# A change to a kernel

A Trainium2 kernel in raw Bass. Each change is traced through the code before it is run; then its result is given, and at the end why.

## The inputs

From the reference program:

~~~python
kernel_name = 'mk_gnn_ffn_d1_gnn_r8_df4d04'
~~~

The reference program's inputs, by name, type and shape:

~~~text
x: float32 [12500, 256]
src: int32 [200000]
dst: int32 [200000]
L0_gnn_W1: float32 [256, 256]
L0_gnn_b1: float32 [256]
L0_gnn_W2: float32 [256, 256]
L0_gnn_b2: float32 [256]
L0_gnn_W3: float32 [256, 256]
L0_gnn_b3: float32 [256]
L0_ffn_W_gat: float32 [256, 16]
L0_ffn_att_src: float32 [4, 4]
L0_ffn_att_dst: float32 [4, 4]
L0_ffn_b_gat: float32 [16]
L0_ffn_ln_gamma: float32 [16]
L0_ffn_ln_beta: float32 [16]
L0_ffn_W1: float32 [4, 256, 512]
L0_ffn_b1: float32 [4, 512]
L0_ffn_W2: float32 [4, 512, 256]
L0_ffn_b2: float32 [4, 256]
L0_ffn_edge_index: int32 [2, 131072]
~~~

## The kernel

This version passes the check below. Parts that the changes do not touch are left out, as marked.

~~~python
from contextlib import ExitStack
import concourse.bass as bass
from concourse import mybir
ALU = mybir.AluOpType
ACT = mybir.ActivationFunctionType
F32 = mybir.dt.float32
BF16 = mybir.dt.bfloat16
I32 = mybir.dt.int32
AX = mybir.AxisListType
P = 128
U = 16
SRC_BITS = 14
# ... lines 13 to 21 left out
        self.eng, self.sem, self.n = eng, sem, 0
# ... lines 23 to 26 left out
def build(nc, x, src, dst, gnn_w, gnn_b, w_gat, att_src, att_dst, b_gat, ln_gamma, ln_beta,
          ew1, eb1, ew2, eb2, edges2, out):
    N, D = x.shape
    NB = -(-N // P)
    TAIL = N - (NB - 1) * P
    KD = D // P
    NE, _, HID = ew1.shape
    KH = HID // P
    HE = w_gat.shape[1]
    NH = HE // NE
    GW = HE + 2 * NH
    RW = HE + 2 * NH
    CH = HE + NH
    E1, E2 = src.shape[0], edges2.shape[1]
# ... lines 41 to 44 left out
    PAIRS = NB // 2
# ... lines 46 to 49 left out
    gat_table = nc.dram_tensor("attention_table", (NB * P, GW), F32).ap()
# ... lines 51 to 53 left out
    sums_dram = nc.dram_tensor("running_features_of_edges", (E1P + 2 * P, D), F32).ap()
    first_dram = nc.dram_tensor("target_scores_at_first_edges", (E2 + NB * P, NH), F32).ap()
# ... lines 56 to 58 left out
    with ExitStack() as ctx:
        def sb(name, shape, dt=F32):
            return ctx.enter_context(nc.sbuf_tensor(name, shape, dt))
        phase_sems = []
        def sem(name):
            s = nc.alloc_semaphore(name=name)
            phase_sems.append(s)
            return s
        def end_phase():
            with nc.Block() as block:
                @block.gpsimd
                def _(pool):
                    for s in phase_sems:
                        pool.sem_clear(s)
            for s in phase_sems:
                nc.release_semaphore(s)
            phase_sems.clear()
        ps = ctx.enter_context(nc.psum_tensor("ps", [P, 8, 512], F32))
# ... lines 77 to 87 left out
        take1 = sb("last_edge_of_gnn_node", [P, NB], I32)
# ... lines 89 to 99 left out
        HG = sb("HG", [P, NB, GW])
# ... lines 101 to 109 left out
        eb1_sb = sb("eb1_sb", [P, NE * KH])
# ... lines 111 to 113 left out
        s_held = ctx.enter_context(nc.semaphore("held"))
# ... lines 115 to 133 left out
        s_w = sem("weights_loaded")
# ... lines 135 to 184 left out
        def sort_keys(dve, link, keys, C, upper, bits, flips, t, s_turn, s_back, first=0):
# ... lines 186 to 221 left out
        def turn_keys(pe, keys, C, s_turn, s_back, first=0):
# ... lines 223 to 237 left out
        class SecondGraph:
# ... lines 239 to 267 left out
            def on_sync(self, sp):
                sp.dma_start(self.dst_i, edges2[1].rearrange("(p c) -> p c", p=P)).then_inc(self.s_in, 16)
                sp.dma_start(self.src_i, edges2[0].rearrange("(p c) -> p c", p=P)).then_inc(self.s_in, 16)
                sp.dma_start(first_dram[0:E2].rearrange("(p a b) f -> p a (b f)", p=P, a=32),
                             zeros[:].unsqueeze(1).broadcast_to([P, 32, P])).then_inc(self.s_z, 16)
                sp.dma_start(run_dram[E2:E2 + P], zeros[:, 0:RW]).then_inc(self.s_z, 16)
            def on_tensor(self, pe):
                count_hots(pe, P, COLS2 // U, ps[:, 5, 0:NB], self.s_hot, self.s_used, self.s_cnt)
                turn_keys(pe, self.keys, COLS2, self.s_turn, self.s_back, 4)
                pe.wait_ge(self.s_sh, 1)
                nc.tensor.matmul(ps[:, 4, 0:1], self.down, self.one[5], start=True, stop=True).then_inc(self.s_shd, 1)
                pe.wait_ge(self.s_sh, 2)
                nc.tensor.matmul(ps[:, 4, 1:2], self.up, self.one[1], start=True, stop=True).then_inc(self.s_shd, 1)
                pe.wait_ge(self.s_cc, 1)
                nc.tensor.matmul(ps[:, 6, 0:NB], ones[:], self.cnt, start=True, stop=True)
                nc.tensor.matmul(ps[:, 6, NB:2 * NB], lower[:], self.cnt, start=True, stop=True).then_inc(self.s_pre, 1)
            def on_vector(self, dve):
# ... lines 285 to 334 left out
                prev, cont, nxt, nof, firstf, last, fixable, tt0, tt1, tt2, tt3, _ = self.one
# ... lines 336 to 395 left out
        PER = NB // CHUNKS
# ... lines 397 to 406 left out
        def order_and_normalise(src_ap, dst_ap):
# ... lines 408 to 428 left out
            prev, cont, nxt, nof, firstf, last, fixable, tt0, tt1, breaks, whole = one
            assert at[0] <= second.dump_at
            spare = onehot[:].rearrange("p a u m -> p (a u m)")
# ... lines 432 to 444 left out
            assert o + NB <= CK // 2 <= second.column_at and PADDED // 2 <= COLS2
            o = second.column_at + COLS2
            number = free[:, o:o + NB].bitcast(I32)
            assert o + NB <= NB * GW
            found = spare[:, 0:NB * SEARCH].bitcast(I32).rearrange("p (b s) -> p b s", s=SEARCH)
            less = spare[:, CK:CK + (PER + 1) * SEARCH].rearrange("p (b s) -> p b s", s=SEARCH)
            assert NB * SEARCH <= CK and CK + (PER + 1) * SEARCH <= 2 * U * P
            (s_pad, s_in, s_src, s_d, s_all, s_brk, s_turn, s_back, s_sorted, s_kept, s_keyed, s_hot, s_free, s_cnt, s_cc,
             s_pre, s_sh, s_shd, s_sq, s_z, s_col, s_d2, s_d3, s_st, s_ag, s_sqr, s_ready, s_tw, s_put, s_blk, s_blkn,
# ... lines 454 to 460 left out
            s_found = [ctx.enter_context(nc.semaphore(f"blocks_in{c}")) for c in range(CHUNKS)]
            s_t0 = [sem("normalised_by_dve"), sem("normalised_by_act")]
            s_xc = [sem(f"x_in_chunk{c}") for c in range(CHUNKS)]
            def load_x(sp, c):
                b0, b1 = c * PER, min((c + 1) * PER, NB - 1)
                sp.dma_start(acc[:, b0 * D:b1 * D].rearrange("p (b f) -> p b f", f=D),
                             x[b0 * P:b1 * P].rearrange("(b p) f -> p b f", p=P)).then_inc(s_xc[c], 16)
            with nc.Block() as block:
                @block.sync
                def _(sp):
                    sp.wait_ge(s_pad, 1)
                    most = P - 16
                    def edges(to, v, s_to):
                        for p0, p1 in ((0, most), (most, P - 1)):
                            sp.dma_start(to[p0:p1], v[p0 * C:p1 * C].rearrange("(p c) -> p c", c=C)).then_inc(s_to, 16)
                        sp.dma_start(to[P - 1:P, 0:REST1], v[(P - 1) * C:E1].rearrange("(p c) -> p c", p=1)).then_inc(s_to, 16)
                    edges(dst_i, dst_ap, s_in)
                    sp.dma_start(follow_i[0:P - 2], dst_ap[C:(P - 1) * C].rearrange("(p c) -> p c", c=C)[:, 0:1], allow_slow_non_contiguous=True).then_inc(s_in, 16)
                    sp.dma_start(follow_i[P - 2:P - 1], dst_ap[(P - 1) * C:(P - 1) * C + 1].rearrange("(p c) -> p c", p=1)).then_inc(s_in, 16)
                    sp.wait_ge(s_pad, 2)
                    edges(src_i, src_ap, s_src)
                    load_x(sp, 0)
                    sp.wait_ge(s_src, 48)
                @block.gpsimd
                def _(pool):
# ... lines 486 to 502 left out
                    nc.gpsimd.iota(second.dump, pattern=[[P, NB]], base=E2, channel_multiplier=1,
# ... lines 504 to 508 left out
                @block.vector
                def _(dve):
                    link = Chain(dve, s_d)
                    nc.vector.memset(dst_i[3 * P // 4:P, REST1:C], N)
                    nc.vector.memset(follow_i, N).then_inc(s_pad, 1)
                    nc.vector.memset(src_i[3 * P // 4:P, REST1:C], 0).then_inc(s_pad, 1)
                    nc.vector.memset(acc[:, (NB - 1) * D:NB * D], 0.0)
                    dve.wait_ge(s_iota, 1)
                    nc.vector.tensor_copy(iota_rep, iota[:].unsqueeze(2).broadcast_to([P, P, U]))
                    nc.vector.memset(down, 0.0)
                    nc.vector.memset(wrap, 0.0)
                    link(nc.vector.memset(up, 0.0))
                    dve.wait_ge(s_c, 1)
                    nc.vector.tensor_copy(down[:, 1:P], ident[:, 0:P - 1])
                    nc.vector.tensor_copy(up[:, 0:P - 1], ident[:, 1:P])
                    nc.vector.tensor_copy(wrap[:, P - 1:P], ident[:, 0:1])
                    dve.wait_ge(s_in, 80)
                    nc.vector.tensor_tensor(rises[:, 0:C - 1], dst_i[:, 0:C - 1], dst_i[:, 1:C], ALU.is_gt)
                    link(nc.vector.tensor_tensor(rises[:, C - 1:C], dst_i[:, C - 1:C], follow_i, ALU.is_gt))
                    link(nc.vector.tensor_reduce(breaks, rises, AX.X, ALU.add))
                    dve.sem_inc(s_all, 1)
                    dve.wait_ge(s_brk, 1)
                    link(nc.vector.tensor_scalar(breaks, ps[:, 0, 0:1], 1.0, None, ALU.min))
                    link(nc.vector.tensor_copy(unsorted_i[:], breaks))
                @block.tensor
                def _(pe):
                    pe.wait_ge(s_c, 1)
                    pe.wait_ge(s_all, 1)
                    nc.tensor.matmul(ps[:, 0, 0:1], ones[:], breaks, start=True, stop=True).then_inc(s_brk, 1)
# ... lines 538 to 541 left out
            with nc.Block() as block:
                @block.sync
                def _(sp):
                    def run():
                        sp.wait_ge(s_sorted, 1)
                        sp.dma_start(key_dram.rearrange("(p c) -> p c", p=P), sorted_in(keys, CK).bitcast(I32)).then_inc(s_kept, 16)
                        sp.wait_ge(s_kept, 16)
                        sp.dma_start(dst_i, key_dram[0:E1P].rearrange("(p c) -> p c", p=P)).then_inc(s_keyed, 16)
                    general(sp, run)
                @block.vector
                def _(dve):
                    def run():
                        link = Chain(dve, s_d2)
                        partition_bits(link, pi, bits_i, bits, flips)
                        link(nc.vector.tensor_scalar(dst_i, dst_i, SRC_BITS, None, ALU.logical_shift_left))
                        link(nc.vector.tensor_tensor(dst_i, src_i, dst_i, ALU.bitwise_or))
                        nc.vector.memset(keys[0].bitcast(I32)[:, C:CK], KEY_BASE | (1 << 2 * SRC_BITS) - 1)
                        link(nc.vector.tensor_scalar(keys[0].bitcast(I32)[:, 0:C], dst_i, KEY_BASE, None, ALU.bitwise_or))
                        for _ in sort_keys(dve, link, keys, CK, upper, bits, flips, t2, s_turn, s_back):
                            pass
                        dve.sem_inc(s_sorted, 1)
                        dve.wait_ge(s_keyed, 16)
                        link(nc.vector.tensor_scalar(src_i, dst_i, (1 << SRC_BITS) - 1, None, ALU.bitwise_and))
                        link(nc.vector.tensor_scalar(dst_i, dst_i, SRC_BITS, None, ALU.logical_shift_right))
                        link(nc.vector.tensor_scalar(dst_i, dst_i, (1 << SRC_BITS) - 1, None, ALU.bitwise_and))
                    general(dve, run)
                @block.tensor
                def _(pe):
                    general(pe, lambda: turn_keys(pe, keys, CK, s_turn, s_back))
# ... lines 571 to 573 left out
            with nc.Block() as block:
                @block.sync
                def _(sp):
                    for c in range(1, CHUNKS):
                        load_x(sp, c)
                    sp.dma_start(acc[0:TAIL, (NB - 1) * D:NB * D], x[(NB - 1) * P:N]).then_inc(s_xc[CHUNKS - 1], 16)
                    for j in range(2):
                        sp.dma_start(sums_dram[E1P + j * P:E1P + (j + 1) * P].rearrange("p (a f) -> p a f", f=P),
                                     zeros[:].unsqueeze(1).broadcast_to([P, D // P, P])).then_inc(s_z, 16)
                    for i in range(3):
                        sp.dma_start(gw_sb[:, i], gnn_w[i].rearrange("(k p) n -> p k n", p=P)).then_inc(s_w, 16)
                        sp.dma_start(gb_sb[:, i], gnn_b[i].rearrange("(a n) -> a n", a=1).broadcast_to([P, D])).then_inc(s_w, 16)
                    sp.dma_start(wg_sb[:, :, 0:HE], w_gat.rearrange("(k p) n -> p k n", p=P)).then_inc(s_w, 16)
# ... lines 587 to 592 stand in the diff
                            sp.wait_ge(s, sum(b < end for b in mine))
# ... lines 594 to 600 stand in the diff
                def _(pool):
                    pool.wait_ge(s_put, 16)
                    pool.wait_ge(s_blk, 1)
                    for c in range(CHUNKS):
                        for b in range(bounds[c], bounds[c + 1]):
                            nc.gpsimd.indirect_dma_start(
                                out=found[:, b], out_offset=None, in_=dst_dram,
                                in_offset=bass.IndirectOffsetOnAxis(ap=block_at[:, b:b + 1], axis=0)).then_inc(s_found[c], 16)
                @block.vector
                def _(dve):
# ... lines 611 to 634 left out
                    for c in range(CHUNKS):
# ... lines 636 to 643 left out
                        link(nc.vector.tensor_tensor(less[:, 0:n], found[:, new], number[:, new].unsqueeze(2).broadcast_to([P, n, SEARCH]),
# ... lines 645 to 662 left out
                    nc.vector.tensor_copy(heads, dst_f[:, 0:1].broadcast_to([P, P]))
                    nc.vector.tensor_copy(begin[:, 0:1], dst_f[:, 0:1])
                    nc.vector.tensor_copy(begin[:, 1:2], dst_f[:, C - 1:C])
                    nc.vector.tensor_scalar(last, dst_f[:, C - 1:C], 1.0, None, ALU.add)
# ... lines 667 to 697 left out
                    link(nc.vector.tensor_copy(take1[:], t))
                @block.tensor
                def _(pe):
                    count_hots(pe, P, HALVES, ps[:, 5, 0:NB], s_hot, s_free, s_cnt)
                    pe.wait_ge(s_cc, 1)
                    nc.tensor.matmul(ps[:, 6, 0:NB], ones[:], cnt, start=True, stop=True)
                    nc.tensor.matmul(ps[:, 6, NB:2 * NB], lower[:], cnt, start=True, stop=True).then_inc(s_pre, 1)
                    pe.wait_ge(s_blk, 1)
                    nc.tensor.matmul(ps[:, 7, 0:NB], up, blocks[:, 0:NB], start=True, stop=False)
                    nc.tensor.matmul(ps[:, 7, 0:NB], wrap, blocks[:, 1:NB + 1], start=False, stop=True).then_inc(s_blkn, 1)
                    for c in range(CHUNKS):
                        b0, b1 = c * PER, (c + 1) * PER
                        pe.wait_ge(s_inn, c + 1)
                        nc.tensor.matmul(ps[:, 7, P + b0:P + b1], up, inside[:, b0:b1], start=True, stop=False)
                        nc.tensor.matmul(ps[:, 7, P + b0:P + b1], wrap, inside[:, b0 + 1:b1 + 1], start=False, stop=True).then_inc(s_innn, 1)
                    pe.wait_ge(s_sh, 1)
                    nc.tensor.transpose(ps[:, 3, 0:P], heads, ident[:])
                    nc.tensor.matmul(ps[:, 4, 0:1], down, last, start=True, stop=True).then_inc(s_shd, 1)
                    pe.wait_ge(s_sh, 2)
                    nc.tensor.matmul(ps[:, 4, 1:2], up, cont, start=True, stop=True).then_inc(s_shd, 1)
                @block.scalar
                def _(act):
                    act.dma_start(dst_dram.rearrange("(p j) s -> p (j s)", p=P), dst_i).then_inc(s_put, 16)
                    for c in range(CHUNKS):
                        sl = tiles_of(c)
                        act.wait_ge(s_ag, c + 1)
                        nc.scalar.activation(rstd[:, sl], mv[:, sl, 1], ACT.Sqrt, bias=eps[:, 0:1]).then_inc(s_sqr, 1)
                        act.wait_ge(s_cc, c + 2)
                        nc.scalar.activation(dinv[:, sl], cnt[:, sl], ACT.Sqrt, bias=ones[:, 0:1]).then_inc(s_sq, 1)
                        act.wait_ge(s_ready, c + 1)
                        for b in range(c * PER + 1, (c + 1) * PER, 2):
                            nc.scalar.activation(acc[:, b * D:(b + 1) * D], acc[:, b * D:(b + 1) * D], ACT.Identity,
                                                 bias=shift[:, b:b + 1], scale=rstd[:, b:b + 1]).then_inc(s_t0[1], 1)
            end_phase()
# ... lines 732 to 735 left out
        outs += [work[:, r * wide:(r + 1) * wide].rearrange("p (c f) -> p c f", f=D) for r in range(2)]
        assert 6 * wide <= NB * D and U * D == 8 * 512
# ... lines 738 to 744 stand in the diff
        turn_in, turn_out = spare[:, 12 * D:16 * D], keep1[:, 0:4 * D]
# ... lines 746 to 751 stand in the diff
            for i in range(PAIRS + max(lag for lag, _ in stages)):
                for lag, body in stages:
# ... lines 754 to 762 stand in the diff
            sums_out = outs[0:2] if l == 0 else outs
            S = len(sums_out)
# ... lines 765 to 772 left out
            s_carry, s_fixd = sem("carries" + n_), sem("fix_done" + n_)
            s_self = [sem(f"own_rows_in{r}" + n_) for r in range(4)]
            s_z, s_zp, s_zt, s_y, s_v, s_u, s_a, s_o = (sem(c + n_) for c in (
# ... lines 776 to 778 left out
            if last:
                s_wx, s_lk, s_st, s_ag, s_sqr, s_rs = (sem(c) for c in (
                    "score_weights", "finish_chain", "block_stats", "quad_moments", "quad_std", "quad_scales"))
                s_xn, s_xp, s_xc, s_h, s_hc, s_go = (sem(c) for c in (
# ... lines 783 to 788 left out
            node_base = [l * 32 * len(range(r, PAIRS, 4)) for r in range(4)]
            final = sums_out[tails[-1][0] % S][:, LAST[-1] - 1]
            chunks_out = [16 * (1 + len(range(r, 4 * LAPS + len(LAST), S))) for r in range(S)]
            def on_scalar(act):
                act.sem_inc(s_free, FREE)
                def put(m, r):
                    nc.scalar.copy(staged[:, r], idx[0][:, bass.ds(m * U, U)]).then_inc(s_stg, 1)
# ... lines 796 to 814 left out
                if last:
# ... lines 816 to 842 left out
                    in_turns((0, turned), (7, std), (12, norm), (14, turned_normed))
# ... lines 844 to 850 left out
                def activate(n, r):
                    act.wait_ge(s_v, n + 5)
                    nc.scalar.activation(flat2(ust[:, r]), flat2(ust[:, r]), ACT.Gelu_apprx_tanh).then_inc(s_u, 1)
                def keep(n, r):
                    act.wait_ge(s_u, n + 5)
                    for a in range(2):
                        b = n * 2 + a
                        ins = nc.scalar.activation(acc[:, bass.ds(b * D, D)], ust[:, r, a], ACT.Copy,
                                                   scale=dinv[:, bass.ds(b, 1)])
                    ins.then_inc(s_a, 1)
# ... lines 861 to 868 stand in the diff
                    pool.wait_ge(s_c, m * U + (U + 1))
                    pool.sem_inc(s_tick, 1)
                    for k in range(U):
                        nc.gpsimd.indirect_dma_start(
                            out=rows_in[r][:, k], out_offset=None, in_=table,
                            in_offset=bass.IndirectOffsetOnAxis(ap=staged[:, r, k:k + 1], axis=0),
# ... lines 875 to 878 left out
                for m, r, uses, size, c in tails:
                    pool.wait_ge(s_c, m * U + (U + 1))
                    for k in range(size):
                        nc.gpsimd.indirect_dma_start(
                            out=rows_in[r][:, k], out_offset=None, in_=table,
                            in_offset=bass.IndirectOffsetOnAxis(ap=idx[0][:, c + k:c + k + 1], axis=0),
                        ).then_inc(s_row[r], 16)
# ... lines 886 to 905 stand in the diff
                        for b in (2 * n, 2 * n + 1):
# ... lines 907 to 913 stand in the diff
                if not last:
                    pe.sem_inc(s_zp, 4)
# ... lines 916 to 918 left out
                if last:
# ... lines 920 to 928 left out
                    def weigh(n, r):
                        pe.wait_ge(s_zt, n + 3)
                        pe.wait_ge(s_v, n + 1)
# ... lines 932 to 945 left out
                    def heads(n, r):
                        pe.wait_ge(s_xc, n + 3)
                        pe.wait_ge(s_hc, n + 1)
# ... lines 949 to 964 left out
                def weigh(n, r):
                    pe.wait_ge(s_zt, n + 5)
                    pe.wait_ge(s_v, n + 1)
# ... lines 968 to 974 left out
            def on_vector(dve):
                if last:
                    link = Chain(dve, s_lk)
                    for w in range(2):
                        link(nc.vector.tensor_tensor(folded[:, w], wg_sb[:, :, 0:HE],
                                                     row16[:, w].unsqueeze(1).broadcast_to([P, KD, HE]), ALU.mult))
# ... lines 981 to 984 left out
                between = second.on_vector(dve) if l == 0 else iter(())
# ... lines 986 to 1001 left out
                    before = (size - 1) % HELD
                for _ in between:
# ... lines 1004 to 1010 stand in the diff
                    def add(n):
# ... lines 1012 to 1018 stand in the diff
                    def bias(n):
                        dve.wait_ge(s_y, n + 1)
# ... lines 1021 to 1026 left out
                        ins.then_inc(s_v, 1)
                    def keep(n):
                        dve.wait_ge(s_v, n + 3)
# ... lines 1030 to 1050 left out
                    def keep_h(n):
                        dve.wait_ge(s_h, n + 1)
                        nc.vector.tensor_copy(HG[:, n * 2:n * 2 + 2],
                                              ps[:, 6 + n % 2, 0:2 * GW].rearrange("p (a e) -> p a e", a=2)).then_inc(s_hc, 1)
                    in_turns((0, add), (3, bias), (4, keep), (5, stats_of), (6, moments_of), (8, scales_of), (16, keep_h))
                    return
                dve.sem_inc(s_v, 4)
# ... lines 1058 to 1064 stand in the diff
                def bias(n, r):
                    dve.wait_ge(s_y, n + 5)
                    dve.wait_ge(s_a, n + 1)
                    for a in range(2):
                        ins = nc.vector.scalar_tensor_tensor(ust[:, r, a], ps[:, 4 + r, a * D:(a + 1) * D],
                                                             dinv[:, bass.ds(n * 2 + a, 1)], gb_sb[:, l],
# ... lines 1071 to 1077 stand in the diff
                for r in range(S):
                    sp.sem_inc(s_out[r], 16)
                def out_chunk(slot, size, c, done):
                    hold(sp, s_free, done)
                    sp.dma_start(sums_rows[:, bass.ds(c, size)], sums_out[slot][:, 0:size]).then_inc(s_out[slot], 16)
# ... lines 1083 to 1089 left out
                if last:
                    for r in range(S):
                        sp.wait_ge(s_out[r], chunks_out[r])
                    def own(n):
# ... lines 1094 to 1096 left out
                    def load_x(n):
# ... lines 1098 to 1105 left out
                    def store(n):
                        sp.wait_ge(s_a, n + 1)
                        sp.dma_start(x1_dram[n * 2 * P:(n + 1) * 2 * P].rearrange("(a p) f -> p a f", p=P),
                                     acc[:, n * 2 * D:(n + 1) * 2 * D].rearrange("p (a f) -> p a f", a=2)).then_inc(s_o, 16)
# ... lines 1110 to 1122 stand in the diff
                        hold(sp, s_z, n - 3)
                    sp.dma_start(selfs[:, r], table[bass.ds(n * 2 * P, 2 * P)].rearrange("(a p) f -> p a f", p=P)).then_inc(s_self[r], 16)
                def store(n, r):
                    hold(sp, s_a, n + 5)
                    sp.dma_start(table[bass.ds(n * 2 * P, 2 * P)].rearrange("(a p) f -> p a f", p=P),
                                 acc[:, bass.ds(n * 2 * D, 2 * D)].rearrange("p (a f) -> p a f", a=2)).then_inc(s_o, 16)
                skewed(sp, PAIRS, (0, own), (9, store), period=4)
# ... lines 1130 to 1174 stand in the diff
        def area(*shape):
            n = 1
# ... lines 1177 to 1193 left out
        fix, fixed = stats_flat[:, 0:RW], stats_flat[:, RW:2 * RW]
        fix_m, fix_e = area(NH), area(2, NH)
        fix_t = area(2, CH)
        assert at[0] <= NB * D
        SLOTS = 9
        SPANS = ((0, 6), (6, 17), (17, 32), (32, PAIRS))
# ... lines 1200 to 1203 left out
        group_of = lambda g: sum(g >= g1 for _, g1 in SPANS)
        ring_x = acc[:, 0:SLOTS * 2 * D].rearrange("p (s a f) -> p s a f", s=SLOTS, a=2)
        assert SLOTS * 2 * D <= 2 * CC * GW
# ... lines 1207 to 1218 left out
        assert v0 + NB * HE <= u0
# ... lines 1220 to 1226 left out
        own = free[:, o:o + NB * NH].rearrange("p (b h) -> p b h", h=NH)
        assert o + NB * NH <= 2 * U * P
        w0 += 2 * NB * HE
        assert w0 + 2 * NE * P <= NB * D and 2 * NE * P <= 3 * KD * D
        diags = [gw_sb[:].rearrange("p l k n -> p (l k n)")[:, 0:2 * NE * P], acc[:, w0:w0 + 2 * NE * P]]
        diags = [v.rearrange("p (a e n) -> p a e n", a=2, e=NE) for v in diags]
        first_rows = run.rearrange("p a b c -> p (a b c)")[:, 0:COLS2 * NH].rearrange("p (c f) -> p c f", f=NH)
        first_lead = fix
# ... lines 1235 to 1238 left out
        assert o + 2 * KH * 2 * P <= 2 * U * D
        s_lead = sem("lead_rows_in")
        s_rows = [sem(f"edge_rows_in{r}") for r in range(2)]
        s_took, s_first, s_ade = sem("edge_rows_used"), sem("first_scores_in"), sem("target_scores_spread")
# ... lines 1243 to 1245 left out
        s_node = [sem(f"node_rows_in{q}") for q in range(len(SPANS))]
# ... lines 1247 to 1253 left out
        s_tail, s_tailt, s_ende, s_endt, s_fixd, s_fixe, s_fixo = (sem(c) for c in (
# ... lines 1255 to 1261 left out
        begins = [min(LAG * (i + 1), PAIRS - 1) for i in range(NC)]
        assert begins[-1] == PAIRS - 1 and begins[-2] + 2 < PAIRS
# ... lines 1264 to 1269 stand in the diff
                for i in range(NC):
                    if i >= 2:
                        pool.wait_ge(s_took, i - 1)
                    for c in range(CC):
                        nc.gpsimd.indirect_dma_start(
                            out=rows[:, i % 2, c], out_offset=None, in_=gat_table,
                            in_offset=bass.IndirectOffsetOnAxis(ap=idx[1][:, i * CC + c:i * CC + c + 1], axis=0),
# ... lines 1277 to 1279 left out
                nc.gpsimd.indirect_dma_start(
                    out=fix, out_offset=None, in_=run_dram,
                    in_offset=bass.IndirectOffsetOnAxis(ap=lead[:, 1:2], axis=0)).then_inc(s_fixrow, 16)
                pool.wait_ge(s_fixed, 1)
                nc.gpsimd.indirect_dma_start(
                    out=run_dram, out_offset=bass.IndirectOffsetOnAxis(ap=lead[:, 2:3], axis=0),
                    in_=fixed, in_offset=None).then_inc(s_fixput, 16)
                pool.wait_ge(s_fixput, 16)
                for b in range(NB):
                    nc.gpsimd.indirect_dma_start(
                        out=node_rows[:, b], out_offset=None, in_=run_dram,
                        in_offset=bass.IndirectOffsetOnAxis(ap=take_at[:, b:b + 1], axis=0)).then_inc(s_node[group_of(b // 2)], 16)
                for q, (g0, g1) in enumerate(SPANS):
# ... lines 1293 to 1306 stand in the diff
                        if x == 0 and g >= 1 and g + 1 < PAIRS:
                            sp.wait_ge(s_up, g * NE)
# ... lines 1309 to 1335 left out
                        load_rows(g + SLOTS - 1)
                for r in range(SLOTS):
# ... lines 1338 to 1344 stand in the diff
                    for a in range(2):
                        to = ps[:, 4 + x % 2, a * D:(a + 1) * D]
                        for m in range(KH):
                            mm = nc.tensor.matmul(to, hid[:, x % 2, m, a * P:(a + 1) * P], w2[:, x, m],
                                                  start=(m == 0), stop=(m == KH - 1), skip_group_check=True)
                    mm.then_inc(s_dn, 1)
# ... lines 1351 to 1356 stand in the diff
                                mm = nc.tensor.matmul(
                                    ps[:, 2 * (x % 2) + m // 2, (m % 2) * 2 * P:(m % 2 + 1) * 2 * P],
                                    w1[:, x, k, m * P:(m + 1) * P], xt[:, r, :, k],
# ... lines 1360 to 1368 left out
                def turn_ends(x):
# ... lines 1370 to 1374 left out
                    if x == 3:
                        pe.wait_ge(s_end2, 1)
                        nc.tensor.transpose(ps[:, 7, 0:CH], ends_s[0:CH, 0:P], ident[0:CH, 0:CH])
                        nc.tensor.transpose(ps[:, 7, CH:2 * CH], ends_m[0:CH, 0:P], ident[0:CH, 0:CH]).then_inc(s_fixd, 1)
                body(PAIRS - 1, 0, (PAIRS - 1) // 2 + 1, turn_ends)
                for g in range(1, PAIRS, 2):
# ... lines 1381 to 1387 left out
                            mm = nc.tensor.matmul(ps[:, k % 4, a * D:(a + 1) * D], diags[k % 2][:, a, x], ring_y[r][:, a, x],
                                                  start=(x == 0), stop=(x == NE - 1), skip_group_check=True)
# ... lines 1390 to 1398 stand in the diff
                        if g * NE + x >= 2:
                            act.wait_ge(s_dn, g * NE + x - 1)
                        for m in range(KH):
                            ge = nc.scalar.activation(hid[:, x % 2, m], ps[:, 2 * (x % 2) + m // 2, (m % 2) * 2 * P:(m % 2 + 1) * 2 * P],
                                                      ACT.Gelu, bias=b1[:, x, m:m + 1])
# ... lines 1404 to 1411 left out
                def keep(i):
                    act.wait_ge(s_run, i + 1)
                    act.wait_ge(s_top, i + 1)
# ... lines 1415 to 1420 stand in the diff
                        if (g, x) == (begins[i] + 2, 3):
                            keep(i)
# ... lines 1423 to 1432 left out
                nc.scalar.activation(fix_e, fix_e, ACT.Exp).then_inc(s_fixo, 1)
# ... lines 1434 to 1460 left out
                for g in range(PAIRS):
# ... lines 1462 to 1464 left out
                    if q < len(SPANS):
                        for step, at in ((node_exps, 0), (node_std, 2), (gate_exps, 5)):
                            if g == min(AHEAD[q - 1] + at, SPANS[q][0] - 1):
# ... lines 1468 to 1475 stand in the diff
                        n = g * NE + x
                        dve.wait_ge(s_dn, n + 1)
                        if g >= 1:
                            dve.wait_ge(s_yo[x], 16 * g)
                        nc.vector.tensor_tensor(yst[:, x], ps[:, 4 + x % 2].rearrange("p (a f) -> p a f", a=2),
                                                b2[:, x].unsqueeze(1).broadcast_to([P, 2, D]), ALU.add).then_inc(s_yc, 1)
                        between(g, x)
                def spread(j):
                    if j == 0:
                        dve.wait_ge(s_first, 16)
                        dve.wait_ge(s_lead, 16)
                        link(nc.vector.tensor_copy(first_rows[:, 0], first_lead[:, CH:GW]))
                    link(nc.vector.tensor_tensor_scan(ade[:, j], carry2[:], first_rows[:, :, j], 0.0, ALU.mult, ALU.add))
                def chunk(i):
# ... lines 1490 to 1505 left out
                    link(nc.vector.tensor_tensor(z, top[:, :, 0:CC], reset2[:, cols].unsqueeze(1).broadcast_to([P, NH, CC]), ALU.add))
# ... lines 1507 to 1509 left out
                    for j in range(NH):
                        if j == NH // 2:
                            yield
                        ins = nc.vector.tensor_tensor(xs[:, j * NE:(j + 1) * NE], h[:, :, j * NE:(j + 1) * NE].rearrange("p c e -> p e c"),
                                                      pw[:, 1, j].unsqueeze(1).broadcast_to([P, NE, CC]), ALU.mult)
# ... lines 1515 to 1529 left out
                def between(g, x):
# ... lines 1531 to 1535 left out
                    for at, count in (((PAIRS - 2, 0), 2), ((PAIRS - 2, 1), 2), ((PAIRS - 2, 2), 3)):
                        for _ in range(count if (g, x) == at else 0):
                            next(steps[-1])
                    if (g, x) == (PAIRS - 2, 3):
                        for _ in steps[-1]:
# ... lines 1541 to 1544 left out
                def ends_of_partitions():
# ... lines 1546 to 1549 left out
                    nc.vector.tensor_copy(tails[:, 1, 0:HE].rearrange("p (h e) -> p h e", e=NE),
                                          tail[:, CH:RW].unsqueeze(2).broadcast_to([P, NH, NE]))
# ... lines 1552 to 1570 left out
                link(nc.vector.tensor_tensor(own, HG[:, :, HE:CH], ad, ALU.add))
                link(nc.vector.scalar_tensor_tensor(own, own, 0.2, own, ALU.mult, ALU.max))
                dve.wait_ge(s_fixd, 1)
                dve.wait_ge(s_fixrow, 16)
                c_s, c_m = ps[:, 7, 0:CH], ps[:, 7, CH + HE:2 * CH]
                link(nc.vector.tensor_tensor(fix_m, fix[:, CH:RW], c_m, ALU.max))
                nc.vector.tensor_tensor(fix_e[:, 0], fix[:, CH:RW], fix_m, ALU.subtract)
                link(nc.vector.tensor_tensor(fix_e[:, 1], c_m, fix_m, ALU.subtract))
                dve.sem_inc(s_fixe, 1)
                nc.vector.tensor_copy(fixed[:, CH:RW], fix_m)
                dve.wait_ge(s_fixo, 1)
                for w, v in enumerate((fix[:, 0:CH], c_s)):
                    nc.vector.tensor_tensor(fix_t[:, w, 0:HE].rearrange("p (h e) -> p h e", e=NE),
                                            v[:, 0:HE].rearrange("p (h e) -> p h e", e=NE),
                                            fix_e[:, w].unsqueeze(2).broadcast_to([P, NH, NE]), ALU.mult)
                    link(nc.vector.tensor_tensor(fix_t[:, w, HE:CH], v[:, HE:CH], fix_e[:, w], ALU.mult))
                link(nc.vector.tensor_tensor(fixed[:, 0:CH], fix_t[:, 0], fix_t[:, 1], ALU.add))
                dve.sem_inc(s_fixed, 1)
                def route(q):
                    g0, g1 = SPANS[q]
                    sl, n = slice(2 * g0, 2 * g1), 2 * (g1 - g0)
                    rows_q, em, tp, ow, sm, gt = node_rows[:, sl], emx[:, sl], tops[:, sl], own[:, sl], sums[:, sl], gates[:, sl]
                    a16, t16, u16_q, m, rs = small[:, 0, sl], small[:, 1, sl], u16[:, sl], mv[:, sl], rstd[:, sl]
                    over = lambda v: v.broadcast_to([P, n, HE])
                    row = lambda i: over(row16[:, i].unsqueeze(1))
                    dve.wait_ge(s_node[q], 16 * n)
                    link(nc.vector.tensor_tensor(em, rows_q[:, :, CH:RW], lonely[:, sl].unsqueeze(2).broadcast_to([P, n, NH]), ALU.add))
# ... lines 1598 to 1603 left out
                    for j in range(NH):
                        heads = slice(j * NE, (j + 1) * NE)
                        nc.vector.tensor_tensor(sm[:, :, heads], rows_q[:, :, heads],
                                                both[:, 0, sl, j:j + 1].broadcast_to([P, n, NE]), ALU.mult)
                        nc.vector.tensor_tensor(a16[:, :, heads], HG[:, sl, heads],
                                                both[:, 1, sl, j:j + 1].broadcast_to([P, n, NE]), ALU.mult)
# ... lines 1610 to 1616 left out
                    for j in range(NH):
                        link(nc.vector.tensor_tensor(a16[:, :, j * NE:(j + 1) * NE], sm[:, :, j * NE:(j + 1) * NE],
                                                     em[:, :, j:j + 1].broadcast_to([P, n, NE]), ALU.mult))
# ... lines 1620 to 1705 left out
~~~

## The check

Each version is built for the chip and then run in the instruction-level simulator with its race detector on. The run must end, and the outputs must be finite and agree with the reference within bounds. A version can fail by a data race, a semaphore race, a deadlock, NaN or inf, wrong values, a read of memory that it has not written, or a refusal by the build. The simulator fills memory that was never written with NaN and refuses most reads of bytes that still belong to an earlier tile.

## Change 1, to the kernel above

~~~diff
--- before.py
+++ after.py
@@ -587,6 +587,7 @@
                     for i, v in enumerate((att_src.rearrange("h e -> (h e)"), att_dst.rearrange("h e -> (h e)"),
                                            b_gat, ln_gamma, ln_beta)):
                         sp.dma_start(row16[:, i], v.rearrange("(a n) -> a n", a=1).broadcast_to([P, HE])).then_inc(s_w, 16)
+                    sp.dma_start(eb1_sb[:].rearrange("p (e k) -> p e k", e=NE), eb1.rearrange("e (k p) -> p e k", p=P), allow_slow_non_contiguous=True).then_inc(s_w, 16)
                     for c in range(CHUNKS):
                         end = (c + 1) * PER
                         for s, mine in zip(s_t0, (by_dve, by_act)):
@@ -594,7 +595,7 @@
                         at = slice(c * PER * P, (c + 1) * PER * P)
                         sp.dma_start(table[at].rearrange("(b p) f -> p b f", p=P),
                                      acc[:, c * PER * D:(c + 1) * PER * D].rearrange("p (b f) -> p b f", f=D)).then_inc(s_tw, 16)
-                    sp.wait_ge(s_w, 16 * 12)
+                    sp.wait_ge(s_w, 16 * 13)
                     sp.wait_ge(s_z, 32)
                     sp.wait_ge(s_tw, 16 * CHUNKS)
                 @block.gpsimd
@@ -738,7 +739,7 @@
         state = [ps[:, k // 2, (k % 2) * D:(k % 2 + 1) * D] for k in range(U)]
         spare = onehot[:].rearrange("p a u m -> p (a u m)")
         selfs = spare[:, 0:4 * 2 * D].rearrange("p (r a f) -> p r a f", r=4, a=2)
-        fix, fixed = spare[:, 8 * D:9 * D], spare[:, 9 * D:10 * D]
+        run_fix, run_fixed = spare[:, 8 * D:9 * D], spare[:, 9 * D:10 * D]
         sums_rows = sums_dram[0:E1P].rearrange("(p c) f -> p c f", p=P)
         pairs4 = [work[:, j * 8 * D:(j + 1) * 8 * D].rearrange("p (r a f) -> p r a f", r=4, a=2) for j in range(4)]
         flat2 = lambda v: v.rearrange("p a f -> p (a f)")
@@ -746,6 +747,8 @@
         turn_in, turn_out = (v.rearrange("p (r a f) -> p r a f", r=2, a=2) for v in (turn_in, turn_out))
         folded = gates[:].rearrange("p b e -> p (b e)")[:, 0:2 * KD * HE].rearrange("p (w k e) -> p w k e", w=2, k=KD)
         QUADS = -(-PAIRS // 4)
+        HEADS = 7
+        assert PAIRS % HEADS == 0
         quad = lambda q: slice(8 * q, min(8 * q + 8, NB))
         s_put = ctx.enter_context(nc.semaphore("first_scores_put"))
         def in_turns(*stages):
@@ -754,9 +757,9 @@
                     if 0 <= i - lag < PAIRS:
                         body(i - lag)
         s_row = [ctx.enter_context(nc.semaphore(f"rows_in{r}")) for r in range(4)]
-        s_node = [ctx.enter_context(nc.semaphore(f"node_sums_in{r}")) for r in range(4)]
-        s_fixin, s_fixo = ctx.enter_context(nc.semaphore("gnn_fix_rows_in")), ctx.enter_context(nc.semaphore("gnn_fix_rows_out"))
-        def layer(l, s_stored=None):
+        s_sums = [ctx.enter_context(nc.semaphore(f"node_sums_in{r}")) for r in range(4)]
+        s_fixin, s_fixout = ctx.enter_context(nc.semaphore("gnn_fix_rows_in")), ctx.enter_context(nc.semaphore("gnn_fix_rows_out"))
+        def layer(l):
             last = l == 2
             if l == 0:
                 second.begin()
@@ -861,8 +864,6 @@
                 skewed(act, PAIRS, (0, turned), (4, activate), (5, keep), period=4)
             def on_gpsimd(pool):
                 pool.sem_inc(s_c, 4 * U)
-                if s_stored is not None:
-                    pool.wait_ge(s_stored, 16 * PAIRS)
                 def gather(m, r):
                     pool.wait_ge(s_stg, m + 1)
                     pool.sem_inc(s_tick, 1)
@@ -886,20 +887,20 @@
                 for r in range(S):
                     pool.wait_ge(s_out[r], chunks_out[r])
                 nc.gpsimd.indirect_dma_start(
-                    out=fix, out_offset=None, in_=sums_dram,
+                    out=run_fix, out_offset=None, in_=sums_dram,
                     in_offset=bass.IndirectOffsetOnAxis(ap=fix_at[:, 0:1], axis=0)).then_inc(s_fixin, 16)
                 pool.wait_ge(s_fixd, 1)
                 nc.gpsimd.indirect_dma_start(
                     out=sums_dram, out_offset=bass.IndirectOffsetOnAxis(ap=fix_at[:, 0:1], axis=0),
-                    in_=fixed, in_offset=None).then_inc(s_fixo, 16)
-                pool.wait_ge(s_fixo, 16 * (l + 1))
+                    in_=run_fixed, in_offset=None).then_inc(s_fixout, 16)
+                pool.wait_ge(s_fixout, 16 * (l + 1))
                 for n in range(PAIRS):
                     if n >= 4:
-                        pool.wait_ge(s_node[n % 4], node_base[n % 4] + 32 * (n // 4))
+                        pool.wait_ge(s_sums[n % 4], node_base[n % 4] + 32 * (n // 4))
                     for b in (2 * n, 2 * n + 1):
                         nc.gpsimd.indirect_dma_start(
                             out=acc[:, b * D:(b + 1) * D], out_offset=None, in_=sums_dram,
-                            in_offset=bass.IndirectOffsetOnAxis(ap=take1[:, b:b + 1], axis=0)).then_inc(s_node[n % 4], 16)
+                            in_offset=bass.IndirectOffsetOnAxis(ap=take1[:, b:b + 1], axis=0)).then_inc(s_sums[n % 4], 16)
                 if last:
                     for n in range(PAIRS):
                         pool.wait_ge(s_hc, n + 3)
@@ -907,7 +908,6 @@
                             nc.gpsimd.indirect_dma_start(
                                 out=first_dram, out_offset=bass.IndirectOffsetOnAxis(ap=put_at[:, b:b + 1], axis=0),
                                 in_=HG[:, b, CH:GW], in_offset=None).then_inc(s_put, 16)
-                    pool.wait_ge(s_put, 16 * NB)
             def on_tensor(pe):
                 if l == 0:
                     second.on_tensor(pe)
@@ -1004,7 +1004,7 @@
                     pass
                 dve.wait_ge(s_carry, 1)
                 dve.wait_ge(s_fixin, 16 * (l + 1))
-                nc.vector.tensor_tensor(fixed, ps[:, 0, 0:D], fix, ALU.add).then_inc(s_fixd, 1)
+                nc.vector.tensor_tensor(run_fixed, ps[:, 0, 0:D], run_fix, ALU.add).then_inc(s_fixd, 1)
                 if last:
                     dve.sem_inc(s_v, 2)
                     dve.sem_inc(s_hc, 2)
@@ -1012,7 +1012,7 @@
                         r = n % 4
                         if n >= 4:
                             dve.wait_ge(s_zp, n - 3)
-                        dve.wait_ge(s_node[r], node_base[r] + 32 * (n // 4 + 1))
+                        dve.wait_ge(s_sums[r], node_base[r] + 32 * (n // 4 + 1))
                         dve.wait_ge(s_self[r], 16 * (n // 4 + 1))
                         nc.vector.tensor_tensor(flat2(zst[:, r]), acc[:, n * 2 * D:(n + 1) * 2 * D], flat2(selfs[:, r]),
                                                 ALU.add).then_inc(s_z, 1)
@@ -1058,7 +1058,7 @@
                 dve.sem_inc(s_a, 4)
                 def add(n, r):
                     dve.wait_ge(s_zp, n + 1)
-                    dve.wait_ge(s_node[r], n * 8 + (node_base[r] + 32 - 8 * r))
+                    dve.wait_ge(s_sums[r], n * 8 + (node_base[r] + 32 - 8 * r))
                     dve.wait_ge(s_self[r], n * 4 + (16 - 4 * r))
                     nc.vector.tensor_tensor(flat2(zst[:, r]), acc[:, bass.ds(n * 2 * D, 2 * D)], flat2(selfs[:, r]),
                                             ALU.add).then_inc(s_z, 1)
@@ -1071,7 +1071,6 @@
                                                              ALU.mult, ALU.add)
                     ins.then_inc(s_v, 1)
                 skewed(dve, PAIRS, (0, add), (3, bias), period=4)
-                dve.wait_ge(s_v, PAIRS + 4)
             def on_sync(sp):
                 if l == 0:
                     second.on_sync(sp)
@@ -1110,13 +1109,15 @@
                     def store_normed(n):
                         sp.wait_ge(s_xc, n + 3)
                         sp.dma_start(xnt_dram[n * 2:n * 2 + 2].rearrange("a p f -> p a f"), turn_out[:, n % 2]).then_inc(s_xo[n % 2], 16)
-                    in_turns((0, own), (1, load_x), (9, store), (17, store_normed))
+                    def store_heads(n):
+                        if n % HEADS == HEADS - 1:
+                            sp.wait_ge(s_hc, n + 3)
+                            b0, b1 = 2 * (n + 1 - HEADS), 2 * (n + 1)
+                            sp.dma_start(gat_table[b0 * P:b1 * P].rearrange("(b p) f -> p b f", p=P), HG[:, b0:b1]).then_inc(s_go, 16)
+                    in_turns((0, own), (1, load_x), (9, store), (17, store_normed), (18, store_heads))
                     sp.wait_ge(s_o, 16 * PAIRS)
                     for r in range(2):
                         sp.wait_ge(s_xo[r], 16 * ((PAIRS + 1 - r) // 2))
-                    sp.wait_ge(s_hc, PAIRS + 2)
-                    sp.dma_start(gat_table.rearrange("(b p) f -> p b f", p=P), HG[:]).then_inc(s_go, 16)
-                    sp.wait_ge(s_go, 16)
                     return
                 def own(n, r):
                     if not (isinstance(n, int) and n < 4):
@@ -1130,45 +1131,24 @@
                 sp.wait_ge(s_o, 16 * PAIRS)
                 if l == 0:
                     sp.wait_ge(second.s_z, 32)
-            return on_scalar, on_gpsimd, on_tensor, on_vector, on_sync, s_o
-        first = layer(0)
-        after = layer(1, first[5])
-        with nc.Block() as block:
-            @block.scalar
-            def _(act):
-                first[0](act)
-                after[0](act)
-            @block.gpsimd
-            def _(pool):
-                first[1](pool)
-                after[1](pool)
-            @block.tensor
-            def _(pe):
-                first[2](pe)
-                after[2](pe)
-            @block.vector
-            def _(dve):
-                first[3](dve)
-                after[3](dve)
-            @block.sync
-            def _(sp):
-                first[4](sp)
-                after[4](sp)
-        end_phase()
-        on_scalar, on_gpsimd, on_tensor, on_vector, on_sync, _ = layer(2)
-        with nc.Block() as block:
-            block.scalar(on_scalar)
-            block.gpsimd(on_gpsimd)
-            block.tensor(on_tensor)
-            block.vector(on_vector)
-            block.sync(on_sync)
-        end_phase()
+            return (on_scalar, on_gpsimd, on_tensor, on_vector, on_sync, s_o) + ((s_go,) if last else ())
+        for l in range(2):
+            on_scalar, on_gpsimd, on_tensor, on_vector, on_sync, _ = layer(l)
+            with nc.Block() as block:
+                block.scalar(on_scalar)
+                block.gpsimd(on_gpsimd)
+                block.tensor(on_tensor)
+                block.vector(on_vector)
+                block.sync(on_sync)
+            end_phase()
+        on_scalar, on_gpsimd, on_tensor, on_vector, on_sync, s_x1out, s_go = layer(2)
         w1 = onehot[:].rearrange("p a u m -> p (a u m)").rearrange("p (e k n) -> p e k n", e=NE, k=KD)
         w2 = work[:, 0:NE * KH * D].rearrange("p (e k n) -> p e k n", e=NE, k=KH)
         o = NE * KH * D + NE * D
         b2 = work[:, NE * KH * D:o].rearrange("p (e n) -> p e n", e=NE)
         b1 = eb1_sb[:].rearrange("p (e k) -> p e k", e=NE)
-        s_ew = sem("expert_weights")
+        s_ew = [sem(f"expert_weights{x}") for x in range(NE)]
+        s_b2 = sem("expert_biases")
         CC = P
         NC = COLS2 // CC
         at = [0]
@@ -1264,6 +1244,9 @@
         with nc.Block() as block:
             @block.gpsimd
             def _(pool):
+                on_gpsimd(pool)
+                pool.wait_ge(s_x1out, 16 * PAIRS)
+                pool.wait_ge(s_go, 16 * (PAIRS // HEADS))
                 nc.gpsimd.indirect_dma_start(
                     out=first_lead, out_offset=None, in_=gat_table,
                     in_offset=bass.IndirectOffsetOnAxis(ap=lead[:, 0:1], axis=0)).then_inc(s_lead, 16)
@@ -1293,14 +1276,16 @@
                     pool.wait_ge(s_node[q], 32 * (g1 - g0))
             @block.sync
             def _(sp):
+                on_sync(sp)
                 def load(g):
                     sp.dma_start(xt[:, g % 2].rearrange("p a k n -> p a (k n)"),
                                  xnt_dram[g * 2:g * 2 + 2].rearrange("a p f -> p a f")).then_inc(s_xt[g % 2], 16)
                 load(0)
-                sp.dma_start(w1, ew1.rearrange("e (k p) n -> p e k n", p=P)).then_inc(s_ew, 16)
-                sp.dma_start(w2, ew2.rearrange("e (k p) n -> p e k n", p=P)).then_inc(s_ew, 16)
-                sp.dma_start(b1, eb1.rearrange("e (k p) -> p e k", p=P), allow_slow_non_contiguous=True).then_inc(s_ew, 16)
-                sp.dma_start(b2.rearrange("p e n -> p (e n)"), eb2.rearrange("(a e) n -> a (e n)", a=1).broadcast_to([P, NE * D])).then_inc(s_ew, 16)
+                for x in range(NE):
+                    sp.dma_start(w1[:, x], ew1[x].rearrange("(k p) n -> p k n", p=P)).then_inc(s_ew[x], 16)
+                    sp.dma_start(w2[:, x], ew2[x].rearrange("(k p) n -> p k n", p=P)).then_inc(s_ew[x], 16)
+                    if x == 0:
+                        sp.dma_start(b2.rearrange("p e n -> p (e n)"), eb2.rearrange("(a e) n -> a (e n)", a=1).broadcast_to([P, NE * D])).then_inc(s_b2, 16)
                 load(1)
                 for g in range(PAIRS):
                     for x in range(NE):
@@ -1338,7 +1323,7 @@
                     sp.wait_ge(s_rout[r], 16 * ((PAIRS - 1 - r) // SLOTS + 1 + (r == (PAIRS - 1) % SLOTS)))
             @block.tensor
             def _(pe):
-                pe.wait_ge(s_ew, 64)
+                on_tensor(pe)
                 def down(g, x):
                     pe.wait_ge(s_gl, g * NE + (x + 3))
                     pe.wait_ge(s_yc, g * NE + (x + 1))
@@ -1351,6 +1336,7 @@
                 def body(g, r, uses, beside=lambda x: None):
                     pe.wait_ge(s_xt[r], uses * 16)
                     for x in range(NE):
+                        pe.wait_ge(s_ew[x], 32)
                         pe.wait_ge(s_gl, g * NE + (x + 1))
                         for m in range(KH):
                             for k in range(KD):
@@ -1390,9 +1376,8 @@
                     mm.then_inc(s_mix, 1)
             @block.scalar
             def _(act):
-                act.wait_ge(s_ew, 64)
+                on_scalar(act)
                 act.sem_inc(s_gl, 2)
-                act.dma_start(first_rows, first_dram[0:E2].rearrange("(p c) f -> p c f", p=P)).then_inc(s_first, 16)
                 def pair(g, between):
                     for x in range(NE):
                         act.wait_ge(s_up, g * NE + x + 1)
@@ -1415,6 +1400,10 @@
                     act.dma_start(run_dram[0:E2].rearrange("(p c) f -> p c f", p=P)[:, i * CC:(i + 1) * CC],
                                   run[:, i % 2]).then_inc(s_out[i % 2], 16)
                 def between(g, x):
+                    if (g, x) == (1, 0):
+                        act.wait_ge(s_put, 16 * NB)
+                        act.wait_ge(s_x1out, 16 * PAIRS)
+                        act.dma_start(first_rows, first_dram[0:E2].rearrange("(p c) f -> p c f", p=P)).then_inc(s_first, 16)
                     for i in range(NC - 1):
                         if (g, x) == (begins[i], 3):
                             exps(i)
@@ -1468,8 +1457,10 @@
                                 step(q)
             @block.vector
             def _(dve):
+                on_vector(dve)
                 link = Chain(dve, s_c)
-                dve.wait_ge(s_ew, 64)
+                dve.wait_ge(s_x1out, 16 * PAIRS)
+                dve.wait_ge(s_b2, 16)
                 dve.sem_inc(s_yc, 2)
                 def pair(g, between):
                     for x in range(NE):
~~~

### Trace

1. The hunks in order.
 - h1: an `eb1_sb` DMA on sync, counted on `s_w`.
 - h2: the `s_w` wait goes from 12 to 13 DMAs.
 - h3, h6, h8, h9, h10: renames `run_fix`, `run_fixed`, `s_sums`, `s_fixout`.
 - h4: `HEADS = 7` and an assert.
 - h5: `layer(l)` loses `s_stored`, and its pool wait goes. In the same region the final `pool.wait_ge(s_put, 16 * NB)` goes.
 - h11: the closing `s_v` wait of DVE goes.
 - h12: the single `gat_table` store becomes grouped stores on `s_go`.
 - h13: layers 0 and 1 get a block each; layer 2 is left unrun until the expert block. `s_ew` becomes a list, and `s_b2` is new.
 - The rest: each engine of the expert block first calls its layer 2 function, with new waits on `s_x1out`, `s_go`, `s_ew[x]`, `s_b2`, `s_put`. The `first_rows` load moves to `(1, 0)` of ACT.

2. `s_w` count. The three-trip loop gives 2 DMAs each, so 6; `wg_sb` gives 1; the `row16` loop gives 5. That is 12, and the new one makes 13, matching `16 * 13`. The DMA writes all of `eb1_sb` with the view that `b1` had, and `allow_slow_non_contiguous=True` is kept. ACT reads `b1` in a later block, after sync has waited. No printed line overwrites `eb1_sb`.

3. Layers 0 and 1. Was the removed `s_stored` wait still needed? Layer 1 gathers `table` rows that layer 0 stored. `on_sync` ends with `sp.wait_ge(s_o, 16 * PAIRS)`, and a block end plus `end_phase` now stand between. The removed `s_v` wait held DVE before the next layer. ACT's `activate(n)` waits `s_v` at n+5, so up to PAIRS+4, and sees every increment before the clear. Held counters `s_sums`, `s_fixin`, `s_fixout`, `s_row` are not cleared and still carry bases such as `l * 32 * ...` and `16 * (l + 1)`. This closes.

4. Late binding. Layer 2's functions now execute after the expert section has rebound outer names. `fix`, `fixed`, `s_node`, `s_fixo` are rebound there, and all printed uses in the layer are renamed. `s_fixd` is assigned inside `layer`, so its rebinding is harmless; `own` and `heads` are local defs; `last` and `s_xc` are local. `selfs` and `turn_in` are bound earlier and not rebound in print. `tails` is used by the layer as a list and by the expert section as an operand; both definitions are left out, so nothing is concluded from it. The return has 6 members for l below 2 and 7 for l = 2, as both unpackings expect.

5. Grouped stores. PAIRS divides by 7; `SPANS` with 32 suggests for example 35, so NB = 70. `store_heads(6)` waits `s_hc` 9 and stores blocks 0 to 13; DVE pre-increments by 2, so 9 means seven copies are done. n = 20 waits 23 and stores 28 to 41. n = 34 waits 37, all 35 copies, and stores 56 to 69. Five DMAs give `s_go` 80, which is `16 * (PAIRS // HEADS)`. Only the full total is waited for, so the shared-semaphore warning of the Trainium skill's DMA page does not bite.

6. Can the `s_hc` wait inside `in_turns` block a feed that DVE needs? At lag 18 for n, sync has issued `own(n+18)`, `load_x(n+17)`, `store(n+9)`, `store_normed(n+1)`. DVE's `keep_h(n)` comes at lag 16, after `add(n+16)` and `keep(n+12)`; both inputs have been issued. ACT's `turned_normed` is at lag 14, and its turned store is at 17. No cycle appears.

7. Overwrites by sync. `w1` fills all 16·D elements of `onehot`, where `selfs`, `run_fix`, `turn_in` lie; `w2`, `b2` fill `work`. Sync issues them after `on_sync`, which has passed `s_hc` PAIRS+2, `s_o` and both `s_xo`. `keep_h` of the last pair follows add, bias, norm, turns and heads of every pair, so every layer reader has ended. `xnt_dram` is read by `load(0)` after the `s_xo` waits.

8. Pool overwrites. The first gather writes `fix` in `stats_flat`; the next go to `rows`, which the assert about `ring_x` in `acc` suggests overlays `acc`. The x1 store reads `acc`; `pool.wait_ge(s_x1out, 16 * PAIRS)` covers that. `s_go` full covers `gat_table`, and through `s_hc` the DVE readers of stats. The 70 puts may still be in flight, but they read `HG`, which the printed lines only read from here.

9. PE and PSUM. Expert matmuls write banks 0 to 5, while layer 2 ends in banks 6 and 7 and earlier ones. The first matmul waits `s_ew[0]` at 32, reached only after sync has seen all of `s_hc`; so no layer read of PSUM is open. The Trainium skill's PSUM page makes any two engines on one bank and quadrant a collision, and the semaphore chain separates them here. `down(g, x)` uses `w2[:, x]` after `body` waited for `s_ew[x]` 32, which counts both weight DMAs. ACT writes `hid` only after `s_up`, hence also after that chain.

10. DVE. `s_b2` is issued after `on_sync`, so it also covers the `turn_out` store reads. `s_x1out` covers `acc`. `b2` is waited for before its first add.

11. `first_rows` moved to `(1, 0)`. The data: `s_put` 16·NB counts every score scatter, and the target `run` is protected by `s_x1out`. Could DVE wait on `s_first` before ACT can get to `(1, 0)`? ACT at tile 4 needs `s_dn` 3. ACT there also waits `s_up` 5, which PE gives only after `down(0, 3)`; that needs `s_yc` 4, and DVE adds 2 up front, so two `yst` adds are needed. A `spread` call in any `between(g, x)` from `(0, 1)` on comes after both adds, so no cycle; one at `(0, 0)` would hang. A call before `pair(0, ...)` would hang, but the calling lines are left out. `begins[0]` is at `(LAG, 3)` or later, so ACT's `exps(0)` is behind `(1, 0)` for LAG of at least 1. No printed line produces a cycle.

12. Semaphores. Layer 2 and the expert phase now hold theirs together; the hidden lists prevent a total, and the printed ones are well under the 256 that the Trainium skill's overview gives. Each wait on `s_x1out`, `s_go`, `s_put` is for a final total, and the clear comes after the block.

13. Forecast: no fault is established. The riskiest new access is the pool gather into `rows` while layer 2 drains; `pool.wait_ge(s_x1out, 16 * PAIRS)` closes it. Remaining doubt lies in hidden rebindings of names and in the place of `spread`. A pass is expected.

Verdict before the run: it passes the check (chance of passing: 73 in 100).

### Result

The version passed the check. It also gave the right result on a Trainium2 chip.

## Why change 1 passed

A near version deadlocked:

~~~text
DeadlockException: Deadlock detected!
simulate(): machine quiescent with 9 timeline(s) still parked — deadlock:
  Core 0: DVE waits for PL, PL waits for ACT, ACT waits for PE, PE waits for DVE.
  The program has branches, so an instruction said to be still to come may never run.
  Core 0: DVE is stuck at I-26339 (EventSemaphore, just before kernel.py:1017): node_sums_in0 (Sem159) is 832 and must be >= 864. PL I-14273 (DMACopy, kernel.py:901) would add 16, but comes 1 instruction after I-14272, where PL is stuck; 25 more instructions would add to it.
[cut]
~~~

From that version to this one:

~~~diff
--- before.py
+++ after.py
@@ -759,5 +759,5 @@
         s_row = [ctx.enter_context(nc.semaphore(f"rows_in{r}")) for r in range(4)]
         s_sums = [ctx.enter_context(nc.semaphore(f"node_sums_in{r}")) for r in range(4)]
-        s_fixin, s_fixo = ctx.enter_context(nc.semaphore("gnn_fix_rows_in")), ctx.enter_context(nc.semaphore("gnn_fix_rows_out"))
+        s_fixin, s_fixout = ctx.enter_context(nc.semaphore("gnn_fix_rows_in")), ctx.enter_context(nc.semaphore("gnn_fix_rows_out"))
         def layer(l):
             last = l == 2
@@ -893,6 +893,6 @@
                 nc.gpsimd.indirect_dma_start(
                     out=sums_dram, out_offset=bass.IndirectOffsetOnAxis(ap=fix_at[:, 0:1], axis=0),
-                    in_=run_fixed, in_offset=None).then_inc(s_fixo, 16)
-                pool.wait_ge(s_fixo, 16 * (l + 1))
+                    in_=run_fixed, in_offset=None).then_inc(s_fixout, 16)
+                pool.wait_ge(s_fixout, 16 * (l + 1))
                 for n in range(PAIRS):
                     if n >= 4:
~~~

Layer 2's function bodies now run inside the expert block, after the expert section has assigned its own `fix`, `fixed`, `s_node` and `s_fixo`. By Python's late binding, a nested function looks up an outer name when it is called. The renames to `run_fix`, `run_fixed`, `s_sums` and `s_fixout` keep layer 2 on its own objects.

The near version kept `s_fixo`. The held counter had reached 32 after two layers and needed 16 more. Instead layer 2 used the expert semaphore: the scatter adds 16 and `nc.scalar.activation(fix_e, fix_e, ACT.Exp).then_inc(s_fixo, 1)` adds 1, so `pool.wait_ge(s_fixo, 16 * (l + 1))`, that is 48, cannot be met.

The message fits. PL is stuck at I-14272, one instruction before the DMACopy I-14273 that would add to `node_sums_in0`; PL's wait on ACT likely reflects that Exp increment. DVE sees 832, two layers' worth, and needs 864. With `s_fixout` the count reaches 48. In the kernel before the change, the layer 2 block was emitted before the expert names were assigned, so the shared name did no harm.

The other overlaps that the printed lines show are closed by full-count waits on `s_x1out`, `s_go`, `s_put`, `s_b2` and `s_ew[x]`, and by the last `s_hc`, `s_o` and `s_xo` waits of layer 2's `on_sync`.

The trace in hindsight. The forecast was right. Step 4 decided it: late binding, with all printed uses renamed.

Step 1 misnumbers hunks: "h3, h6, h8, h9, h10: renames" should be 3, 5, 7, 9, 10 and 11; the two removed pool waits, which it puts under h5, are hunks 6 and 8; the `s_v`, `gat_table` and block hunks are 12, 13 and 14.

Steps 5 and 8 guessed sizes. The near run gives 832/2/32 = 13 pairs in ring 0, and divisibility by 7 makes PAIRS 49. So "Five DMAs give `s_go` 80" should be seven and 112; "n = 34 waits 37" should be n = 48 and 51, storing 84 to 97; "70 puts" should be 98.

Steps 8 and 11 leaned on left-out layouts and `spread` calls; the pass settles both in the simulator. Step 9's "Expert matmuls write banks 0 to 5" misses banks 6 and 7, which the transposes of `turn_ends` write at the last pair; they come after the same `s_ew[0]` wait in PE's order, so its conclusion stands.

To carry over. When emission of nested functions moves below later assignments in the same Python scope, check every outer name they read for rebinding there, semaphores as well as buffers.
